# First full raw-Bass DLRM tower: gathers, one-hot table lookups, pair products and MLP, software-pipelined over 256-sample units on five engines

A Trainium2 kernel in raw Bass, reviewed for correctness before it was run.

## The reference

~~~python
import numpy as np
import jax
import jax.numpy as jnp
def _softmax(x, axis=-1):
    return jax.nn.softmax(x, axis=axis)
def _gelu(x):
    return jax.nn.gelu(x, approximate=True)
def _silu(x):
    return jax.nn.silu(x)
def _sigmoid(x):
    return jax.nn.sigmoid(x)
def _layernorm(x, axis=-1, eps=1e-05):
    m = jnp.mean(x, axis=axis, keepdims=True)
    v = jnp.var(x, axis=axis, keepdims=True)
    return (x - m) / jnp.sqrt(v + eps)
def _scatter_add(tgt, idx, src, axis=0):
    return tgt.at[idx].add(src)
def _segment_sum(src, seg, n):
    return jax.ops.segment_sum(src, seg, n)
kernel_name = 'mk_dlrm_tower_d1_rec_r8_f8644c'
def setup_inputs(seed: int=0):
    np.random.seed(seed)
    _w = jnp.asarray
    def _rec_inputs():
        import jax
        import jax.numpy as jnp
        _tk = jax.random.key(seed)
        ids = jnp.stack([jax.random.randint(jax.random.fold_in(_tk, 200 + f), (2048,), 0, v, jnp.int32) for f, v in enumerate([1000, 12500, 12500, 12500, 12500, 1000, 1250, 125000, 1250, 1000, 1000, 1000, 12500, 1000, 1250, 1250, 1250, 1000, 1000, 1000, 12500, 1250, 1000, 12500, 1250, 1000])], axis=1)
        tbl_0 = 0.05 * jax.random.normal(jax.random.fold_in(_tk, 500 + 0), (1000, 128), jnp.float32)
        tbl_1 = 0.05 * jax.random.normal(jax.random.fold_in(_tk, 500 + 1), (12500, 128), jnp.float32)
        tbl_2 = 0.05 * jax.random.normal(jax.random.fold_in(_tk, 500 + 2), (12500, 128), jnp.float32)
        tbl_3 = 0.05 * jax.random.normal(jax.random.fold_in(_tk, 500 + 3), (12500, 128), jnp.float32)
        tbl_4 = 0.05 * jax.random.normal(jax.random.fold_in(_tk, 500 + 4), (12500, 128), jnp.float32)
        tbl_5 = 0.05 * jax.random.normal(jax.random.fold_in(_tk, 500 + 5), (1000, 128), jnp.float32)
        tbl_6 = 0.05 * jax.random.normal(jax.random.fold_in(_tk, 500 + 6), (1250, 128), jnp.float32)
        tbl_7 = 0.05 * jax.random.normal(jax.random.fold_in(_tk, 500 + 7), (125000, 128), jnp.float32)
        tbl_8 = 0.05 * jax.random.normal(jax.random.fold_in(_tk, 500 + 8), (1250, 128), jnp.float32)
        tbl_9 = 0.05 * jax.random.normal(jax.random.fold_in(_tk, 500 + 9), (1000, 128), jnp.float32)
        tbl_10 = 0.05 * jax.random.normal(jax.random.fold_in(_tk, 500 + 10), (1000, 128), jnp.float32)
        tbl_11 = 0.05 * jax.random.normal(jax.random.fold_in(_tk, 500 + 11), (1000, 128), jnp.float32)
        tbl_12 = 0.05 * jax.random.normal(jax.random.fold_in(_tk, 500 + 12), (12500, 128), jnp.float32)
        tbl_13 = 0.05 * jax.random.normal(jax.random.fold_in(_tk, 500 + 13), (1000, 128), jnp.float32)
        tbl_14 = 0.05 * jax.random.normal(jax.random.fold_in(_tk, 500 + 14), (1250, 128), jnp.float32)
        tbl_15 = 0.05 * jax.random.normal(jax.random.fold_in(_tk, 500 + 15), (1250, 128), jnp.float32)
        tbl_16 = 0.05 * jax.random.normal(jax.random.fold_in(_tk, 500 + 16), (1250, 128), jnp.float32)
        tbl_17 = 0.05 * jax.random.normal(jax.random.fold_in(_tk, 500 + 17), (1000, 128), jnp.float32)
        tbl_18 = 0.05 * jax.random.normal(jax.random.fold_in(_tk, 500 + 18), (1000, 128), jnp.float32)
        tbl_19 = 0.05 * jax.random.normal(jax.random.fold_in(_tk, 500 + 19), (1000, 128), jnp.float32)
        tbl_20 = 0.05 * jax.random.normal(jax.random.fold_in(_tk, 500 + 20), (12500, 128), jnp.float32)
        tbl_21 = 0.05 * jax.random.normal(jax.random.fold_in(_tk, 500 + 21), (1250, 128), jnp.float32)
        tbl_22 = 0.05 * jax.random.normal(jax.random.fold_in(_tk, 500 + 22), (1000, 128), jnp.float32)
        tbl_23 = 0.05 * jax.random.normal(jax.random.fold_in(_tk, 500 + 23), (12500, 128), jnp.float32)
        tbl_24 = 0.05 * jax.random.normal(jax.random.fold_in(_tk, 500 + 24), (1250, 128), jnp.float32)
        tbl_25 = 0.05 * jax.random.normal(jax.random.fold_in(_tk, 500 + 25), (1000, 128), jnp.float32)
        _rk = jax.random.fold_in(_tk, 7)
        r_dense_features = -0.000520686 + 1.00062 * jax.random.normal(jax.random.fold_in(_rk, 101), (2048, 128), jnp.float32)
        W_top1 = 0.0405887 * jax.random.normal(jax.random.fold_in(_tk, 801), (607, 512), jnp.float32)
        W_top2 = 0.0441942 * jax.random.normal(jax.random.fold_in(_tk, 802), (512, 256), jnp.float32)
        W_top3 = 0.0625 * jax.random.normal(jax.random.fold_in(_tk, 803), (256, 1), jnp.float32)
        b_top1 = jnp.zeros((512,), jnp.float32)
        b_top2 = jnp.zeros((256,), jnp.float32)
        return (r_dense_features, ids, tbl_0, tbl_1, tbl_2, tbl_3, tbl_4, tbl_5, tbl_6, tbl_7, tbl_8, tbl_9, tbl_10, tbl_11, tbl_12, tbl_13, tbl_14, tbl_15, tbl_16, tbl_17, tbl_18, tbl_19, tbl_20, tbl_21, tbl_22, tbl_23, tbl_24, tbl_25, W_top1, b_top1, W_top2, b_top2, W_top3)
    r_dense_features, ids, tbl_0, tbl_1, tbl_2, tbl_3, tbl_4, tbl_5, tbl_6, tbl_7, tbl_8, tbl_9, tbl_10, tbl_11, tbl_12, tbl_13, tbl_14, tbl_15, tbl_16, tbl_17, tbl_18, tbl_19, tbl_20, tbl_21, tbl_22, tbl_23, tbl_24, tbl_25, W_top1, b_top1, W_top2, b_top2, W_top3 = _rec_inputs()
    def _L0_rec_setup():
        import jax, jax.numpy as jnp
        import numpy as np
        F = 26
        N = F + 1
        _TRIU_I, _TRIU_J = np.triu_indices(N, k=1)
        key = jax.random.key(seed)
        k1, k2 = jax.random.split(key)
        B, D = (2048, 128)
        dense_features = jax.random.normal(k1, (B, D), dtype=jnp.float32)
        sparse_features = jax.random.normal(k2, (B, F, D), dtype=jnp.float32)
        return {'dense_features': dense_features, 'sparse_features': sparse_features}
    _L0_rec_all = _L0_rec_setup()
    _L0_rec_in = {k: v for k, v in _L0_rec_all.items() if k in ()}
    del _L0_rec_all
    return {'r_dense_features': r_dense_features, 'ids': ids, 'tbl_0': tbl_0, 'tbl_1': tbl_1, 'tbl_2': tbl_2, 'tbl_3': tbl_3, 'tbl_4': tbl_4, 'tbl_5': tbl_5, 'tbl_6': tbl_6, 'tbl_7': tbl_7, 'tbl_8': tbl_8, 'tbl_9': tbl_9, 'tbl_10': tbl_10, 'tbl_11': tbl_11, 'tbl_12': tbl_12, 'tbl_13': tbl_13, 'tbl_14': tbl_14, 'tbl_15': tbl_15, 'tbl_16': tbl_16, 'tbl_17': tbl_17, 'tbl_18': tbl_18, 'tbl_19': tbl_19, 'tbl_20': tbl_20, 'tbl_21': tbl_21, 'tbl_22': tbl_22, 'tbl_23': tbl_23, 'tbl_24': tbl_24, 'tbl_25': tbl_25, 'W_top1': W_top1, 'b_top1': b_top1, 'W_top2': W_top2, 'b_top2': b_top2, 'W_top3': W_top3}
def reference(r_dense_features, ids, tbl_0, tbl_1, tbl_2, tbl_3, tbl_4, tbl_5, tbl_6, tbl_7, tbl_8, tbl_9, tbl_10, tbl_11, tbl_12, tbl_13, tbl_14, tbl_15, tbl_16, tbl_17, tbl_18, tbl_19, tbl_20, tbl_21, tbl_22, tbl_23, tbl_24, tbl_25, W_top1, b_top1, W_top2, b_top2, W_top3):
    import jax
    import jax.numpy as jnp
    def _L0_rec_ref(dense_features, sparse_features):
        import jax, jax.numpy as jnp
        import numpy as np
        F = 26
        N = F + 1
        _TRIU_I, _TRIU_J = np.triu_indices(N, k=1)
        combined = jnp.concatenate([dense_features[:, None, :], sparse_features], axis=1)
        interactions = jnp.einsum('bnd,bmd->bnm', combined, combined)
        interactions_flat = interactions[:, _TRIU_I, _TRIU_J]
        return jnp.concatenate([dense_features, interactions_flat], axis=1)
    e = jnp.stack([tbl_0[ids[:, 0]], tbl_1[ids[:, 1]], tbl_2[ids[:, 2]], tbl_3[ids[:, 3]], tbl_4[ids[:, 4]], tbl_5[ids[:, 5]], tbl_6[ids[:, 6]], tbl_7[ids[:, 7]], tbl_8[ids[:, 8]], tbl_9[ids[:, 9]], tbl_10[ids[:, 10]], tbl_11[ids[:, 11]], tbl_12[ids[:, 12]], tbl_13[ids[:, 13]], tbl_14[ids[:, 14]], tbl_15[ids[:, 15]], tbl_16[ids[:, 16]], tbl_17[ids[:, 17]], tbl_18[ids[:, 18]], tbl_19[ids[:, 19]], tbl_20[ids[:, 20]], tbl_21[ids[:, 21]], tbl_22[ids[:, 22]], tbl_23[ids[:, 23]], tbl_24[ids[:, 24]], tbl_25[ids[:, 25]]], axis=1)
    z = _L0_rec_ref(r_dense_features, e)
    z = z.reshape(z.shape[0], -1)
    h = jnp.concatenate([z, r_dense_features], axis=1)
    h = jnp.maximum(h @ W_top1 + b_top1, 0.0)
    h = jnp.maximum(h @ W_top2 + b_top2, 0.0)
    y = h @ W_top3
    return y
_drawn_inputs = setup_inputs
def setup_inputs(seed=0):
    import zlib
    import numpy as np
    out = dict(_drawn_inputs(seed))
    spreads = {'b_top1': (0.0, 0.1), 'b_top2': (0.0, 0.1)}
    factors = {}
    for name, (base, spread) in spreads.items():
        noise = np.random.default_rng([zlib.crc32(name.encode()), seed]).standard_normal(out[name].shape)
        drawn = base * np.exp(spread * noise) if base else spread * noise
        out[name] = jnp.asarray(drawn.astype(out[name].dtype))
    for name, factor in factors.items():
        out[name] = (out[name] * factor).astype(out[name].dtype)
    return out
~~~

## The kernel

A first version; none has passed the check yet.

The kernel computes the whole tower in eight units of 256 samples. Nineteen embedding tables are gathered by indirect DMA and transposed on TensorE. Seven 1000-row tables stay in SBUF as float32r high and low parts and are looked up by one-hot matmuls. Pair products run four samples to a matmul, go through a DRAM scratch to put pairs on partitions, and feed three layers with both dense blocks of `W_top1` merged. The next unit's loads and lookups are meant to overlap the current unit's products and the previous unit's layers.

~~~python
from contextlib import ExitStack
import concourse.bass as bass
from concourse import mybir
F32 = mybir.dt.float32
F32R = mybir.dt.float32r
I32 = mybir.dt.int32
U32 = mybir.dt.uint32
ALU = mybir.AluOpType
ACT = mybir.ActivationFunctionType
P = 128
SUB = 128
UNIT = 2 * SUB
HOT = (0, 5, 9, 10, 11, 13, 17)
NTAB = 26
NF = NTAB + 1
COLD = tuple(t for t in range(NTAB) if t not in HOT)
ORDER = (0,) + tuple(1 + t for t in COLD) + tuple(1 + t for t in HOT)
NCOLD, NHOT = len(COLD), len(HOT)
NPAIR = NF * (NF - 1) // 2
ZCH = 3
ZP = NPAIR // ZCH
PB = 4
BATCHES = [list(range(k, min(k + PB, NCOLD + 1))) for k in range(0, NCOLD + 1, PB)]
NB = len(BATCHES)
SLOT = 32
QUADS = SUB // 4
GQ = 8
GB = QUADS // GQ
LOW = NF // 2
def pair_rows():
    at, k = {}, P
    for a in range(NF):
        for b in range(a + 1, NF):
            at[a, b] = k
            k += 1
    return [at[min(ORDER[n], ORDER[m]), max(ORDER[n], ORDER[m])] for n in range(NF) for m in range(n + 1, NF)]
def pair_runs():
    runs, at = [], 0
    for n in range(NF - 1):
        m, left = n, NF - 1 - n
        while left:
            k = min(left, ZP - at % ZP)
            runs.append((n, m, at // ZP, at % ZP, k))
            at, m, left = at + k, m + k, left - k
    return runs
RUNS = pair_runs()
def reached(eng, semaphore, value):
    if not isinstance(value, int) or value > 0:
        eng.wait_ge(semaphore, value)
def settle(eng, passed):
    eng.sem_inc(passed, 1)
def dlrm(nc, dense, ids, ids_by_table, tables, W1, b1, W2, b2, W3, out):
    B, D = dense.shape
    H1, H2 = W2.shape
    O1, O2 = H1 // P, H2 // P
    NU = B // UNIT
    GROUPS = O1 + O2 + 1
    CH = {t: -(-tables[t].shape[0] // P) for t in HOT}
    assert len(set(CH.values())) == 1
    NCH = CH[HOT[0]]
    TP = tables[HOT[0]].shape[0] // NCH
    assert TP * NCH == tables[HOT[0]].shape[0] and D == P
    HC = NCH // 2
    PIECES = 2 * NHOT
    scratch = nc.dram_tensor("gram_scratch", [2, NF - 1, NF - 1, UNIT], F32, kind="Internal").ap()
    with ExitStack() as ctx:
        def sb(name, shape, dt=F32):
            return ctx.enter_context(nc.sbuf_tensor(name, shape, dt))
        def ps(name, shape, dt=F32):
            return ctx.enter_context(nc.psum_tensor(name, shape, dt))
        def sem(name):
            return ctx.enter_context(nc.semaphore(name))
        ident = sb("ident", [P, P])
        row_number = sb("row_number", [P, NCH])
        w1 = sb("w1", [P, 1 + ZCH, H1])
        w1_tail = sb("w1_tail", [P, H1])
        w2 = sb("w2", [P, O1, H2])
        w3 = sb("w3", [P, O2])
        bias1 = sb("bias1", [P, O1])
        bias2 = sb("bias2", [P, O2])
        hot_hi = sb("hot_hi", [P, NHOT, NCH, D], F32R)
        hot_lo = sb("hot_lo", [P, NHOT, NCH, D], F32R)
        ids_sb = sb("ids_sb", [P, 2, NTAB], I32)
        rows = sb("rows", [P, 2, 1 + NCOLD, D])
        hot_ids = sb("hot_ids", [P, NHOT, UNIT], I32)
        onehot = sb("onehot", [P, 2, HC, UNIT], F32R)
        feats = sb("feats", [P, 4, SUB, SLOT])
        gram = sb("gram", [P, NF - 1, SUB])
        z = sb("z", [P, 2, ZCH, UNIT])
        h1 = sb("h1", [P, O1, UNIT])
        h2 = sb("h2", [P, O2, UNIT])
        y = sb("y", [1, UNIT])
        turned = ps("turned", [P, 2, PB, P])
        sums = ps("sums", [P, 2, 2 * UNIT])
        quads = ps("quads", [P, 2, GQ, P])
        ident_zero, ident_ready, rownum_ready = sem("ident_zero"), sem("ident_ready"), sem("rownum_ready")
        pad_ready = sem("pad_ready")
        w_loaded = sem("w_loaded")
        w1_merged = sem("w1_merged")
        staged = [sem(f"staged{t}") for t in range(NHOT)]
        hi_ready, hot_ready = sem("hi_ready"), sem("hot_ready")
        sp_passed, pool_passed = sem("sp_passed"), sem("pool_passed")
        ids_loaded = sem("ids_loaded")
        dense_loaded = [sem(f"dense_loaded{a}") for a in range(2)]
        rows_loaded = [[sem(f"rows_loaded{a}_{k}") for k in range(NB)] for a in range(2)]
        hot_ids_loaded = sem("hot_ids_loaded")
        turned_ready, turned_taken = sem("turned_ready"), sem("turned_taken")
        onehot_ready, onehot_used = sem("onehot_ready"), sem("onehot_used")
        sum_ready, sum_taken = sem("sum_ready"), sem("sum_taken")
        quads_ready, quads_taken_v, quads_taken_s = sem("quads_ready"), sem("quads_taken_v"), sem("quads_taken_s")
        gram_stored = sem("gram_stored")
        z_loaded = [sem("z_loaded0"), sem("z_loaded1")]
        out_stored = sem("out_stored")
        def stage(t):
            per_buffer = SUB * SLOT // (NCH * D)
            at = t % per_buffer * NCH * D
            return feats[0:TP, 2 + t // per_buffer, :, :].rearrange("p s f -> p (s f)")[:, at:at + NCH * D]
        def sums_before(u):
            return 2 * NHOT + (NHOT + GROUPS) * (u - 1)
        def features(q, first, count):
            return feats[:, q, :, first:first + count].rearrange("p s f -> p f s")
        def per_unit(step):
            def run(eng):
                step(0, 0)
                with eng.Fori(0, (NU - 2) // 2) as i:
                    step(2 * i + 1, 1)
                    step(2 * i + 2, 0)
                step(NU - 1, 1)
            return run
        block = ctx.enter_context(nc.Block())
        @block.sync
        def _(sp):
            def load_unit(u):
                for k in range(NB):
                    for a in range(2):
                        reached(sp, rows_loaded[a][k], 16 * sum(f > 0 for f in BATCHES[k]) * u)
                    settle(sp, sp_passed)
                sp.dma_start(ids_sb[:, :, :], ids[bass.ds(u * UNIT, UNIT), :].rearrange("(a p) f -> p a f", p=P)
                             ).then_inc(ids_loaded, 16)
                for a in range(2):
                    reached(sp, turned_ready, 2 * NB * u - 2 * NB + a * NB + 1)
                    settle(sp, sp_passed)
                    sp.dma_start(rows[:, a, 0, :], dense[bass.ds(u * UNIT + a * SUB, SUB), :]
                                 ).then_inc(dense_loaded[a], 16)
                reached(sp, onehot_ready, PIECES * u)
                settle(sp, sp_passed)
                sp.dma_start(hot_ids[0:TP, :, :],
                             ids_by_table[0:NHOT, bass.ds(u * UNIT, UNIT)].unsqueeze(0).to_broadcast([TP, NHOT, UNIT])
                             ).then_inc(hot_ids_loaded, 16)
            def step(u, par, j, more):
                if more:
                    load_unit(u + 1)
                reached(sp, z_loaded[par], 16 * len(RUNS) * j)
                settle(sp, sp_passed)
                for a in range(2):
                    reached(sp, quads_taken_v, 2 * GB * u + (a + 1) * GB)
                    reached(sp, quads_taken_s, 2 * GB * u + (a + 1) * GB)
                    settle(sp, sp_passed)
                    for n0, n1 in ((0, LOW), (LOW, NF - 1)):
                        sp.dma_start(scratch[par, n0:n1, n0:, a * SUB:(a + 1) * SUB], gram[n0:n1, n0:, :]
                                     ).then_inc(gram_stored, 16)
                reached(sp, gram_stored, 64 * u + 64)
                settle(sp, sp_passed)
                if not isinstance(u, int) or u > 0:
                    sp.wait_ge(sum_ready, sums_before(u))
                settle(sp, sp_passed)
                for n, m, c, p, k in RUNS:
                    sp.dma_start(z[p:p + k, par, c, :], scratch[par, n, m:m + k, :]).then_inc(z_loaded[par], 16)
            load_unit(0)
            for t in range(NHOT):
                sp.dma_start(stage(t), tables[HOT[t]].rearrange("(p c) d -> p (c d)", c=NCH)).then_inc(staged[t], 16)
            sp.dma_start(w1[:, 0, :], W1[0:P, :]).then_inc(w_loaded, 16)
            sp.dma_start(w1_tail[:, :], W1[P + NPAIR:2 * P + NPAIR, :]).then_inc(w_loaded, 16)
            sp.dma_start(w1[0:ZP, 1:1 + ZCH, :], W1[P:P + NPAIR, :].rearrange("(c p) n -> p c n", p=ZP)
                         ).then_inc(w_loaded, 16)
            sp.dma_start(w2[:, :, :], W2.rearrange("(c p) n -> p c n", p=P)).then_inc(w_loaded, 16)
            sp.dma_start(w3[:, :], W3).then_inc(w_loaded, 16)
            sp.dma_start(bias1[:, :], b1).then_inc(w_loaded, 16)
            sp.dma_start(bias2[:, :], b2).then_inc(w_loaded, 16)
            step(0, 0, 0, True)
            with sp.Fori(0, (NU - 2) // 2) as i:
                step(2 * i + 1, 1, i, True)
                step(2 * i + 2, 0, i + 1, True)
            step(NU - 1, 1, NU // 2 - 1, False)
        @block.gpsimd
        def _(pool):
            nc.gpsimd.memset(ident[:, :], 0.0).then_inc(ident_zero, 1)
            pool.wait_ge(ident_zero, 1)
            nc.gpsimd.affine_select(out=ident[:, :], in_=ident[:, :], compare_op=ALU.not_equal, fill=1.0, base=0,
                                    pattern=[[-1, P]], channel_multiplier=1).then_inc(ident_ready, 1)
            nc.gpsimd.iota(row_number[:, :], pattern=[[1, NCH]], base=0, channel_multiplier=NCH,
                           allow_small_or_imprecise_dtypes=True).then_inc(rownum_ready, 1)
            def step(u, par):
                reached(pool, ids_loaded, 16 * u + 16)
                settle(pool, pool_passed)
                for a in range(2):
                    for k, batch in enumerate(BATCHES):
                        reached(pool, turned_ready, 2 * NB * u - 2 * NB + a * NB + k + 1)
                        settle(pool, pool_passed)
                        for f in batch:
                            if f == 0:
                                continue
                            t = COLD[f - 1]
                            nc.gpsimd.indirect_dma_start(
                                out=rows[:, a, f, :], out_offset=None, in_=tables[t],
                                in_offset=bass.IndirectOffsetOnAxis(ap=ids_sb[:, a, t:t + 1].bitcast(U32), axis=0),
                            ).then_inc(rows_loaded[a][k], 16)
            per_unit(step)(pool)
        @block.tensor
        def _(pe):
            def transposes(u, par, a):
                for k, batch in enumerate(BATCHES):
                    if k == 0:
                        pe.wait_ge(dense_loaded[a], 16 * u + 16)
                    pe.wait_ge(rows_loaded[a][k], 16 * sum(f > 0 for f in batch) * (u + 1))
                    reached(pe, turned_taken, 2 * NB * u + a * NB + k - 1)
                    for n, f in enumerate(batch):
                        last = nc.tensor.transpose(turned[:, (a * NB + k) % 2, n, :], rows[:, a, f, :], ident[:, :])
                    last.then_inc(turned_ready, 1)
            def lookups(u, n, bank):
                for t in range(NHOT):
                    reached(pe, sum_taken, n + t - 1)
                    for c2 in range(2):
                        pe.wait_ge(onehot_ready, PIECES * u + 2 * t + c2 + 1)
                        for c in range(HC):
                            chunk = c2 * HC + c
                            nc.tensor.matmul(sums[:, (bank + t) % 2, 0:UNIT], hot_hi[0:TP, t, chunk, :],
                                             onehot[0:TP, c2, c, :], start=(chunk == 0), stop=False)
                            last = nc.tensor.matmul(sums[:, (bank + t) % 2, 0:UNIT], hot_lo[0:TP, t, chunk, :],
                                                    onehot[0:TP, c2, c, :], start=False, stop=(chunk == NCH - 1))
                        last.then_inc(sum_ready if c2 else onehot_used, 1)
            def products(u, par, a):
                q = 2 * par + a
                pe.wait_ge(sum_taken, NHOT if isinstance(u, int) and u == 0 else sums_before(u))
                pe.wait_ge(turned_taken, 2 * NB * u + (a + 1) * NB)
                for b in range(GB):
                    reached(pe, quads_taken_v, 2 * GB * u + a * GB + b - 1)
                    reached(pe, quads_taken_s, 2 * GB * u + a * GB + b - 1)
                    for g in range(GQ):
                        four = feats[:, q, 4 * (b * GQ + g):4 * (b * GQ + g + 1), :]
                        last = nc.tensor.matmul(quads[:, b % 2, g, 0:4 * (NF - 1)], four.rearrange("p s f -> p (s f)"),
                                                four[:, :, 1:NF], start=True, stop=True)
                    last.then_inc(quads_ready, 1)
            def layers(u, par, j, n, bank):
                def group(g, terms):
                    pe.wait_ge(sum_taken, n + g - 1)
                    for k, (lhs, rhs) in enumerate(terms):
                        last = nc.tensor.matmul(sums[0:lhs.shape[1], (bank + g) % 2, 0:UNIT], lhs, rhs,
                                                start=(k == 0), stop=(k == len(terms) - 1))
                    last.then_inc(sum_ready, 1)
                dense_t = feats[:, 2 * par:2 * par + 2, :, 0]
                pe.wait_ge(z_loaded[par], 16 * len(RUNS) * (j + 1))
                for o in range(O1):
                    cols = slice(o * P, (o + 1) * P)
                    group(o, [(w1[:, 0, cols], dense_t)]
                          + [(w1[0:ZP, 1 + c, cols], z[0:ZP, par, c, :]) for c in range(ZCH)])
                pe.wait_ge(sum_taken, n + O1)
                for o in range(O2):
                    group(O1 + o, [(w2[:, c, o * P:(o + 1) * P], h1[:, c, :]) for c in range(O1)])
                pe.wait_ge(sum_taken, n + O1 + O2)
                group(O1 + O2, [(w3[:, c:c + 1], h2[:, c, :]) for c in range(O2)])
            pe.wait_ge(rownum_ready, 1)
            pe.wait_ge(ident_ready, 1)
            pe.wait_ge(hot_ready, NHOT)
            lookups(0, 0, 0)
            transposes(0, 0, 0)
            lookups(1, NHOT, NHOT)
            pe.wait_ge(pad_ready, 2)
            products(0, 0, 0)
            transposes(0, 0, 1)
            products(0, 0, 1)
            pe.wait_ge(w_loaded, 16 * 7)
            pe.wait_ge(w1_merged, 1)
            def step(u, par, j, more):
                n, bank = sums_before(u), sums_before(par) % 2
                transposes(u, par, 0)
                if more:
                    lookups(u + 1, n, bank)
                    n, bank = n + NHOT, bank + NHOT
                products(u, par, 0)
                transposes(u, par, 1)
                layers(u - 1, 1 - par, j - 1 + par, n, bank)
                products(u, par, 1)
            with pe.Fori(0, (NU - 2) // 2) as i:
                step(2 * i + 1, 1, i, True)
                step(2 * i + 2, 0, i + 1, True)
            step(NU - 1, 1, NU // 2 - 1, False)
            n = sums_before(NU - 1) + GROUPS
            layers(NU - 1, 1, NU // 2 - 1, n, n)
        def take_quads(eng, copy, taken, samples, u, a):
            for b in range(GB):
                eng.wait_ge(quads_ready, 2 * GB * u + a * GB + b + 1)
                if b == 0:
                    reached(eng, gram_stored, 64 * u + 32 * a)
                for s in samples:
                    block_s = quads[32 * s:32 * s + NF - 1, b % 2, :, s * (NF - 1):(s + 1) * (NF - 1)]
                    at = 4 * b * GQ + s
                    last = copy(gram[0:NF - 1, :, at:at + 4 * GQ - s:4], block_s.rearrange("p g m -> p m g"))
                last.then_inc(taken, 1)
        @block.vector
        def _(dve):
            nc.vector.memset(feats[:, 0:2, :, NF:SLOT], 0.0).then_inc(pad_ready, 1)
            for t in range(NHOT):
                dve.wait_ge(hi_ready, t + 1)
                nc.vector.tensor_tensor(hot_lo[0:TP, t, :, :].rearrange("p c d -> p (c d)"), stage(t),
                                        hot_hi[0:TP, t, :, :].rearrange("p c d -> p (c d)").bitcast(F32),
                                        ALU.subtract).then_inc(hot_ready, 1)
            dve.wait_ge(hot_ready, NHOT)
            nc.vector.memset(feats[:, 2:4, :, NF:SLOT], 0.0).then_inc(pad_ready, 1)
            def make_onehots(u, n):
                dve.wait_ge(hot_ids_loaded, 16 * u + 16)
                for t in range(NHOT):
                    for c2 in range(2):
                        if c2 == 0:
                            reached(dve, onehot_used, NHOT * u + t)
                        else:
                            reached(dve, sum_ready, n + t)
                        for c in range(HC):
                            chunk = c2 * HC + c
                            last = nc.vector.tensor_scalar(onehot[0:TP, c2, c, :], hot_ids[0:TP, t, :],
                                                           row_number[0:TP, chunk:chunk + 1], None, ALU.is_equal)
                        last.then_inc(onehot_ready, 1)
            def step(u, more):
                if more:
                    make_onehots(u + 1, NHOT if isinstance(u, int) and u == 0 else sums_before(u))
                for a in range(2):
                    take_quads(dve, nc.vector.tensor_copy, quads_taken_v, (0, 1), u, a)
            dve.wait_ge(rownum_ready, 1)
            make_onehots(0, 0)
            step(0, True)
            dve.wait_ge(w_loaded, 16 * 7)
            nc.vector.tensor_tensor(w1[:, 0, :], w1[:, 0, :], w1_tail[:, :], ALU.add).then_inc(w1_merged, 1)
            with dve.Fori(0, (NU - 2) // 2) as i:
                step(2 * i + 1, True)
                step(2 * i + 2, True)
            step(NU - 1, False)
        @block.scalar
        def _(act):
            def take_turned(u, par, a):
                for k, batch in enumerate(BATCHES):
                    act.wait_ge(turned_ready, 2 * NB * u + a * NB + k + 1)
                    nc.scalar.activation(features(2 * par + a, batch[0], len(batch)),
                                         turned[:, (a * NB + k) % 2, 0:len(batch), :], ACT.Copy
                                         ).then_inc(turned_taken, 1)
            def take_lookups(u, par, n, bank):
                for t in range(NHOT):
                    act.wait_ge(sum_ready, n + t + 1)
                    nc.scalar.activation(feats[:, 2 * par:2 * par + 2, :, 1 + NCOLD + t],
                                         sums[:, (bank + t) % 2, 0:UNIT].rearrange("p (a s) -> p a s", a=2), ACT.Copy
                                         ).then_inc(sum_taken, 1)
            def take_layers(u, n, bank):
                def group(g, out_ap, m, func, **more):
                    act.wait_ge(sum_ready, n + g + 1)
                    nc.scalar.activation(out_ap, sums[0:m, (bank + g) % 2, 0:UNIT], func, **more
                                         ).then_inc(sum_taken, 1)
                for o in range(O1):
                    group(o, h1[:, o, :], P, ACT.Relu, bias=bias1[:, o:o + 1])
                for o in range(O2):
                    group(O1 + o, h2[:, o, :], P, ACT.Relu, bias=bias2[:, o:o + 1])
                reached(act, out_stored, 16 * u)
                group(O1 + O2, y[0:1, :], 1, ACT.Copy)
                act.wait_ge(sum_taken, n + GROUPS)
                act.dma_start(out[bass.ds(u * UNIT, UNIT), :].rearrange("n o -> o n"), y[0:1, :]
                              ).then_inc(out_stored, 16)
            def take_products(u, a):
                take_quads(act, lambda o, i: nc.scalar.activation(o, i, ACT.Copy), quads_taken_s, (2, 3), u, a)
            for t in range(NHOT):
                act.wait_ge(staged[t], 16)
                nc.scalar.activation(hot_hi[0:TP, t, :, :].rearrange("p c d -> p (c d)"), stage(t), ACT.Copy
                                     ).then_inc(hi_ready, 1)
            take_lookups(0, 0, 0, 0)
            take_turned(0, 0, 0)
            act.wait_ge(hot_ready, NHOT)
            take_lookups(1, 1, NHOT, NHOT)
            take_products(0, 0)
            take_turned(0, 0, 1)
            take_products(0, 1)
            act.wait_ge(w_loaded, 16 * 7)
            def step(u, par, more):
                n, bank = sums_before(u), sums_before(par) % 2
                take_turned(u, par, 0)
                if more:
                    take_lookups(u + 1, 1 - par, n, bank)
                    n, bank = n + NHOT, bank + NHOT
                take_products(u, 0)
                take_turned(u, par, 1)
                take_layers(u - 1, n, bank)
                take_products(u, 1)
            with act.Fori(0, (NU - 2) // 2) as i:
                step(2 * i + 1, 1, True)
                step(2 * i + 2, 0, True)
            step(NU - 1, 1, False)
            n = sums_before(NU - 1) + GROUPS
            take_layers(NU - 1, n, n)
            act.wait_ge(out_stored, 16 * NU)
def kernel(**inputs):
    import numpy as np
    import concourse.bacc as bacc
    from concourse.bass_utils import run_bass_kernel_spmd as run
    nc = bacc.Bacc("TRN2", target_bir_lowering=False, num_devices=1)
    arrays = {}
    def given(name, a):
        a = np.ascontiguousarray(a)
        arrays[name] = a
        return nc.dram_tensor(name, a.shape, mybir.dt.from_np(a.dtype), kind="ExternalInput").ap()
    B = inputs["r_dense_features"].shape[0]
    dense = given("dense", inputs["r_dense_features"])
    ids = given("ids", inputs["ids"])
    ids_by_table = given("ids_by_table", np.asarray(inputs["ids"]).T[list(HOT)])
    tables = [given(f"table{t}", inputs[f"tbl_{t}"]) for t in range(NTAB)]
    W1 = np.asarray(inputs["W_top1"])
    order = list(range(P)) + pair_rows() + list(range(P + NPAIR, 2 * P + NPAIR))
    W1 = given("W1", W1[order])
    W2 = given("W2", inputs["W_top2"])
    b1, b2, W3 = (given(n, np.asarray(inputs[n]).reshape(-1, P).T) for n in ("b_top1", "b_top2", "W_top3"))
    out = nc.dram_tensor("out", [B, 1], F32, kind="ExternalOutput").ap()
    dlrm(nc, dense, ids, ids_by_table, tables, W1, b1, W2, b2, W3, out)
    return run(nc, [arrays], core_ids=[0]).results[0]["out"]
~~~

## The check

The check is the build for the chip, then a run in the instruction-level simulator with its race detector on. The run must end, and the outputs must be finite and agree with the reference within bounds. The ways it can end:

A. it passes
B. a data race: two accesses to the same memory (SBUF, PSUM or DRAM) that nothing orders, a PSUM bank conflict among them
C. a semaphore race: a wait that different increments can meet, or an increment or clear that is not ordered with a wait and can change what the wait sees
D. deadlock or hang: instructions wait on each other for ever, whether the build finds the cycle, the simulator stops, or the run times out
E. NaN or inf turns up in an output or on the way
F. wrong values: finite, but they differ from the reference by more than the check allows
G. a read of memory that was never written or still holds another tile's data, or an access out of bounds
H. the build refuses the kernel: no space, an operand or instruction that the hardware rules do not allow, or a check of the builder such as low-precision accumulation
I. the chip stops the program with an error

## The review, before the run

**Order across engines (least trusted: `load_unit` in the sync block).** The constants are NB = 5, NHOT = 7, PIECES = 14, NU = 8.

SP runs `load_unit(0)`, the stage and weight loads, then `step(0, 0, 0, True)`, which opens with `load_unit(1)`. Its waits come in this order:
- All `rows_loaded` of unit 0. The gathers need only `ids_loaded`, so these pass.
- `reached(sp, turned_ready, 2 * NB * u - 2 * NB + a * NB + 1)`: 1 for a = 0, 6 for a = 1.
- `reached(sp, onehot_ready, PIECES * u)`, and only then the `hot_ids` DMA for unit 1.

PE runs `lookups(0, 0, 0)`, `transposes(0, 0, 0)`, `lookups(1, NHOT, NHOT)`, `products(0, 0, 0)`, `transposes(0, 0, 1)`. Each `transposes` call adds 5 to `turned_ready`, so the count is 5 when PE enters `lookups(1, ...)`. The sixth increment comes from `transposes(0, 0, 1)`, behind that call.

`lookups(1, ...)` first waits for `onehot_ready` >= 14 + 1. The fifteenth increment comes from DVE's `make_onehots(1, NHOT)`. That starts with `dve.wait_ge(hot_ids_loaded, 16 * u + 16)`, which is 32. `load_unit(0)` gave 16; the other 16 come from the DMA that SP has not reached.

The cycle closes:
- SP holds at `turned_ready` >= 6 with 5.
- PE holds at `onehot_ready` >= 15 with 14.
- DVE holds at `hot_ids_loaded` >= 32 with 16.

ACT stops in `take_lookups(1, ...)` at `sum_ready` >= 8 with 7. Pool stops in its unit 1 at the first a = 1 gather, also on `turned_ready` >= 6. No other line increments these semaphores, and timing cannot change the result. The loop's `step` has the same order, so every unit would repeat it. Issuing `hot_ids` before the a = 1 dense load would cut this cycle, since `onehot_ready` >= 14 is met by then.

**Other orderings checked.**
- `sums`: `sums_before(u)` = 14u, so bank parity matches the counts. PE waits for `n + t - 1` or `n + g - 1`, which frees the bank used two sums earlier. Safe.
- `turned` and `quads`: same two-deep rule. DVE reads `quads` quadrants 0 and 1, ACT reads 2 and 3, and PE writes the other pair of banks. No bank × quadrant conflict.
- `onehot`: half 0 is guarded by `onehot_used` >= 7u + t, half 1 by `sum_ready` >= n + t. Both match.
- `stage(t)` inside `feats[:, 2:4]`: ACT's read precedes `hi_ready`, DVE's read precedes `hot_ready`, and the memset and `take_lookups(1, ...)` wait for all seven. Safe.
- `gram`: refill for a = 1 waits for `64 * u + 32`. The a = 1 stores wait for both `quads_taken` counts, so later increments cannot meet that wait early.
- `z_loaded[par]`: SP waits for the full previous count before issuing 28 more loads. Every DMA semaphore is fully reached before its next round.

**Space.** SBUF is about 200,500 B per partition, under the roughly 208 KiB usable. PSUM is 2 + 2 + 4 banks, exactly eight.

**Layout.** Rows 8p + c match `row_number` for TP = 125. 351 pairs = 3 × 117, and `RUNS` follows `pair_rows`. The gram slices give 8 samples for each s.

**Uninitialised data.** Slots 27 to 31 of `feats` are zeroed before the first product. `gram` is filled whole before each store.

**Numerics.** The high part plus the rounded remainder keeps the lookups close to fp32; the remaining matmuls are fp32. No overflow source.

**Build.** The float32r operands are paired, and both are written as float32r. Small doubt remains over AP shapes such as the two-dimensional moving operand against a flat output.

Chances: A 2%, B 3%, C 2%, D 86%, E 0%, F 1%, G 1%, H 4%, I 1%.

Forecast: D

## The result

The version deadlocked.

~~~text
DeadlockException: Deadlock detected!
simulate(): machine quiescent with 49 timeline(s) still parked — deadlock:
  core 0 I-1204: parked on DeviceAcquire { device: Engine { engine: PE, component: WAIT_STAGE }, role: OTHER, parts: DeviceParts { mask: 65535, mode: 0 } }
  core 0 I-1204: parked on SemWait { wait: SyncWait { sync_type: semaphore, id: 133, ant_name: Some("onehot_ready"), wait_mode: sem_ge_imm, wait_value: Some(15), wait_reg: None }, receive_overhead_ns: 29 }
  core 0 I-1205: parked on DeviceAcquire { device: Engine { engine: PE, component: WAIT_STAGE }, role: OTHER, parts: DeviceParts { mask: 65535, mode: 0 } }
  core 0 I-1206: parked on DeviceAcquire { device: Engine { engine: PE, component: WAIT_STAGE }, role: OTHER, parts: DeviceParts { mask: 65535, mode: 0 } }
  core 0 I-1207: parked on DeviceAcquire { device: Engine { engine: PE, component: WAIT_STAGE }, role: OTHER, parts: DeviceParts { mask: 65535, mode: 0 } }
  core 0 I-1208: parked on DeviceAcquire { device: Engine { engine: PE, component: WAIT_STAGE }, role: OTHER, parts: DeviceParts { mask: 65535, mode: 0 } }
  core 0 I-1209: parked on DeviceAcquire { device: Engine { engine: PE, component: WAIT_STAGE }, role: OTHER, parts: DeviceParts { mask: 65535, mode: 0 } }
  core 0 I-1210: parked on DeviceAcquire { device: Engine { engine: PE, component: WAIT_STAGE }, role: OTHER, parts: DeviceParts { mask: 65535, mode: 0 } }
  core 0 I-1211: parked on DeviceAcquire { device: Engine { engine: PE, component: WAIT_STAGE }, role: OTHER, parts: DeviceParts { mask: 65535, mode: 0 } }
  core 0 I-2622: parked on Se
~~~

## The repair

A later version passed the same check. Against the failing version:

~~~diff
--- before.py
+++ after.py
@@ -80,7 +80,7 @@
         bias2 = sb("bias2", [P, O2])
         hot_hi = sb("hot_hi", [P, NHOT, NCH, D], F32R)
         hot_lo = sb("hot_lo", [P, NHOT, NCH, D], F32R)
-        ids_sb = sb("ids_sb", [P, 2, NTAB], I32)
+        ids_sb = sb("ids_sb", [P, 2, 2, NTAB], I32)
         rows = sb("rows", [P, 2, 1 + NCOLD, D])
         hot_ids = sb("hot_ids", [P, NHOT, UNIT], I32)
         onehot = sb("onehot", [P, 2, HC, UNIT], F32R)
@@ -100,7 +100,7 @@
         staged = [sem(f"staged{t}") for t in range(NHOT)]
         hi_ready, hot_ready = sem("hi_ready"), sem("hot_ready")
         sp_passed, pool_passed = sem("sp_passed"), sem("pool_passed")
-        ids_loaded = sem("ids_loaded")
+        ids_loaded = [sem("ids_loaded0"), sem("ids_loaded1")]
         dense_loaded = [sem(f"dense_loaded{a}") for a in range(2)]
         rows_loaded = [[sem(f"rows_loaded{a}_{k}") for k in range(NB)] for a in range(2)]
         hot_ids_loaded = sem("hot_ids_loaded")
@@ -119,40 +119,35 @@
             return 2 * NHOT + (NHOT + GROUPS) * (u - 1)
         def features(q, first, count):
             return feats[:, q, :, first:first + count].rearrange("p s f -> p f s")
-        def per_unit(step):
-            def run(eng):
-                step(0, 0)
-                with eng.Fori(0, (NU - 2) // 2) as i:
-                    step(2 * i + 1, 1)
-                    step(2 * i + 2, 0)
-                step(NU - 1, 1)
-            return run
         block = ctx.enter_context(nc.Block())
         @block.sync
         def _(sp):
-            def load_unit(u):
-                for k in range(NB):
-                    for a in range(2):
-                        reached(sp, rows_loaded[a][k], 16 * sum(f > 0 for f in BATCHES[k]) * u)
-                    settle(sp, sp_passed)
-                sp.dma_start(ids_sb[:, :, :], ids[bass.ds(u * UNIT, UNIT), :].rearrange("(a p) f -> p a f", p=P)
-                             ).then_inc(ids_loaded, 16)
-                for a in range(2):
-                    reached(sp, turned_ready, 2 * NB * u - 2 * NB + a * NB + 1)
-                    settle(sp, sp_passed)
-                    sp.dma_start(rows[:, a, 0, :], dense[bass.ds(u * UNIT + a * SUB, SUB), :]
-                                 ).then_inc(dense_loaded[a], 16)
+            def load_ids(u, par):
                 reached(sp, onehot_ready, PIECES * u)
                 settle(sp, sp_passed)
                 sp.dma_start(hot_ids[0:TP, :, :],
                              ids_by_table[0:NHOT, bass.ds(u * UNIT, UNIT)].unsqueeze(0).to_broadcast([TP, NHOT, UNIT])
                              ).then_inc(hot_ids_loaded, 16)
+                for k in range(NB):
+                    for a in range(2):
+                        reached(sp, rows_loaded[a][k], 16 * sum(f > 0 for f in BATCHES[k]) * (u - 1))
+                    settle(sp, sp_passed)
+                sp.dma_start(ids_sb[:, par, :, :],
+                             ids[bass.ds(u * UNIT, UNIT), :].rearrange("(a p) f -> p a f", p=P)
+                             ).then_inc(ids_loaded[par], 16)
+            def load_dense(u, a):
+                reached(sp, turned_ready, 2 * NB * u - 2 * NB + a * NB + 1)
+                settle(sp, sp_passed)
+                sp.dma_start(rows[:, a, 0, :], dense[bass.ds(u * UNIT + a * SUB, SUB), :]
+                             ).then_inc(dense_loaded[a], 16)
             def step(u, par, j, more):
                 if more:
-                    load_unit(u + 1)
+                    load_ids(u + 1, 1 - par)
                 reached(sp, z_loaded[par], 16 * len(RUNS) * j)
                 settle(sp, sp_passed)
                 for a in range(2):
+                    if more:
+                        load_dense(u + 1, a)
                     reached(sp, quads_taken_v, 2 * GB * u + (a + 1) * GB)
                     reached(sp, quads_taken_s, 2 * GB * u + (a + 1) * GB)
                     settle(sp, sp_passed)
@@ -163,10 +158,11 @@
                 settle(sp, sp_passed)
                 if not isinstance(u, int) or u > 0:
                     sp.wait_ge(sum_ready, sums_before(u))
-                settle(sp, sp_passed)
                 for n, m, c, p, k in RUNS:
                     sp.dma_start(z[p:p + k, par, c, :], scratch[par, n, m:m + k, :]).then_inc(z_loaded[par], 16)
-            load_unit(0)
+            load_ids(0, 0)
+            load_dense(0, 0)
+            load_dense(0, 1)
             for t in range(NHOT):
                 sp.dma_start(stage(t), tables[HOT[t]].rearrange("(p c) d -> p (c d)", c=NCH)).then_inc(staged[t], 16)
             sp.dma_start(w1[:, 0, :], W1[0:P, :]).then_inc(w_loaded, 16)
@@ -190,8 +186,8 @@
                                     pattern=[[-1, P]], channel_multiplier=1).then_inc(ident_ready, 1)
             nc.gpsimd.iota(row_number[:, :], pattern=[[1, NCH]], base=0, channel_multiplier=NCH,
                            allow_small_or_imprecise_dtypes=True).then_inc(rownum_ready, 1)
-            def step(u, par):
-                reached(pool, ids_loaded, 16 * u + 16)
+            def step(u, par, j):
+                reached(pool, ids_loaded[par], 16 * j + 16)
                 settle(pool, pool_passed)
                 for a in range(2):
                     for k, batch in enumerate(BATCHES):
@@ -203,9 +199,13 @@
                             t = COLD[f - 1]
                             nc.gpsimd.indirect_dma_start(
                                 out=rows[:, a, f, :], out_offset=None, in_=tables[t],
-                                in_offset=bass.IndirectOffsetOnAxis(ap=ids_sb[:, a, t:t + 1].bitcast(U32), axis=0),
+                                in_offset=bass.IndirectOffsetOnAxis(ap=ids_sb[:, par, a, t:t + 1].bitcast(U32), axis=0),
                             ).then_inc(rows_loaded[a][k], 16)
-            per_unit(step)(pool)
+            step(0, 0, 0)
+            with pool.Fori(0, (NU - 2) // 2) as i:
+                step(2 * i + 1, 1, i)
+                step(2 * i + 2, 0, i + 1)
+            step(NU - 1, 1, NU // 2 - 1)
         @block.tensor
         def _(pe):
             def transposes(u, par, a):
~~~

## Which parts matter

Each of these was run through the same check:

- only the part of the repair at lines 83 to 83 (from `ids_sb = sb("ids_sb", [P, 2, NTAB], I32)`) of the failing version: was refused by the build ("AssertionError: in_.size() = 6656, out.size() = 13312 in_.shape = (128, 2, 26), out.shape = (128, 2, 2, 26) /   line 417, in kernel: dlrm(nc, dense, ids, ids_by_table, tables, W1, b1, W2, b2, W3, out) /   line 131, in dlrm: @block.sync")
- the repair without its part at lines 83 to 83 (from `ids_sb = sb("ids_sb", [P, 2, NTAB], I32)`) of the failing version: was refused by the build ("IndexError: too many indices for AP: access pattern is 3-dimensional, but 4 were indexed /   line 417, in kernel: dlrm(nc, dense, ids, ids_by_table, tables, W1, b1, W2, b2, W3, out) /   line 123, in dlrm: @block.sync")

## Why

**The fault.** It lies in the order inside `load_unit` on the sync engine, set against the order of calls on TensorE.

Sync first runs `load_unit(0)`, then the table and weight loads, then `step(0, 0, 0, True)`, which opens with `load_unit(1)`. In code order that call does the following:

1. It waits for the unit 0 gathers and loads the ids of unit 1. The gathers depend only on `ids_loaded`, so this passes.
2. It waits on `reached(sp, turned_ready, 2 * NB * u - 2 * NB + a * NB + 1)`. With NB = 5 and u = 1 that is 1 for a = 0 and 6 for a = 1.
3. Only after both does it start the `hot_ids` DMA of unit 1.

TensorE runs in this order:

1. `lookups(0, 0, 0)`
2. `transposes(0, 0, 0)`, which brings `turned_ready` to 5
3. `lookups(1, NHOT, NHOT)`
4. `products(0, 0, 0)`
5. `transposes(0, 0, 1)`, which gives the sixth increment

VectorE runs `make_onehots(0, 0)`, which brings `onehot_ready` to 14. It then enters `make_onehots(1, ...)` through `step(0, True)`, and its first line there waits for `hot_ids_loaded` at 32. The count is 16.

The holds therefore form a ring:
- Sync waits for the sixth `turned_ready`, which stands behind `lookups(1, NHOT, NHOT)` on TensorE.
- TensorE waits there for the fifteenth `onehot_ready`, which VectorE must give.
- VectorE waits for the DMA that stands behind sync's wait.

The tool shows TensorE's place: I-1204 on `onehot_ready` with `wait_value: Some(15)`. PIECES is 14, so 15 = 14·1 + 0 + 0 + 1. Only the first `onehot_ready` wait of `lookups(1, ...)` asks for it; the `sum_taken` >= 6 wait in front of it is met. The entries I-1205 to I-1211 queue at TensorE's wait stage, and the last one, I-2622, is cut off at `parked on Se`. The listing is cut off before sync or VectorE appears by name, so their places come from the code.

**The repair.** `load_ids` now issues the `hot_ids` DMA after `reached(sp, onehot_ready, PIECES * u)` alone. That wait is 14 for unit 1, which `make_onehots(0, 0)` meets. The `turned_ready` waits move to `load_dense`, called inside `step` after `load_ids`. VectorE can then build the one-hots of unit 1, TensorE leaves `lookups(1, ...)`, and `transposes(0, 0, 1)` supplies the sixth increment. The order is corrected and no wait needed for the data is dropped, so this is a cure.

By the code, the other changes do not cut the ring:
- The doubled `ids_sb` lets the ids of the next unit load while the current gathers still use theirs. The `(u - 1)` in the `rows_loaded` wait and the two `ids_loaded` semaphores follow from that. One semaphore would no longer do, because two ids loads may be in flight.
- Dropping `per_unit` only gives the Pool loop its `j`.
- No line waits on `sp_passed`, so the removed `settle` plays no part in the ring.

**What the runs decide.** Both part runs concern only the declaration of `ids_sb`. Each was refused by the build, so they show only that its shape and its indexing must change together.

Moving the `hot_ids` DMA ahead of the a = 1 dense load, with everything else kept, should be enough by hand trace; not run. The evidence does not settle whether the split of the dense loads or the double buffer is needed for anything beyond overlap.

## On a chip

On a chip it should hang as well; not run there. The engines have separate instruction streams joined only by semaphores, and the three waits need one another whatever the timing. The Trainium skill's page "Debugging Trainium Hangs" names an unsatisfiable set of semaphore waits as a cause of kernel hangs.

## The review in hindsight

The review was right in letter and in cause. The deciding step was to list sync's waits for unit 1 beside TensorE's calls and count: "The sixth increment comes from `transposes(0, 0, 1)`, behind that call." It then followed `onehot_ready` at 15 back through VectorE to the `hot_ids` DMA and so back to sync. The tool's `wait_value: Some(15)` on `onehot_ready` is the number it gave for TensorE.

It also closed the ways out: no other line increments these semaphores, and the loop body keeps the same order. Its suggestion, issuing `hot_ids` before the a = 1 dense load, is an order that the repair contains, though the repair changes more. The counts it gave for ScalarE and Pool agree with the code but do not appear in the printed part of the log. One slip changes nothing: `lookups(1, ...)` first waits for `sum_taken` >= 6, which is met, and `onehot_ready` >= 15 is its second wait.

## What to carry to other kernels

When one queue issues loads for several consumers, list its waits in order and ask of each DMA which earlier wait on that queue holds it back, even where that wait guards a different buffer. Then find the instruction that meets the wait and see what stands before it on its own engine. In a software-pipelined prologue, do this with real numbers for the first prefetched unit. A load must not stand behind a wait that can be met only by work that itself waits, directly or through other engines, for that load.
